# A change to a kernel

A Trainium2 kernel in raw Bass. Each change is traced through the code before it is run; then its result is given, and at the end why.

## The inputs

From the reference program:

~~~python
kernel_name = 'mk_decoder_postln_d1_seqx_r4_370b8a'
~~~

The reference program's inputs, by name, type and shape:

~~~text
x: float32 [2, 512, 1024]
ctx_4096: float32 [2, 1024, 1024]
L0_attn_w_q: float32 [1024, 4096]
L0_attn_w_k: float32 [1024, 1024]
L0_attn_w_v: float32 [1024, 1024]
L0_attn_w_o: float32 [4096, 1024]
L0_attn_w_lq: float32 [1024, 256]
L0_attn_w_lk: float32 [256, 4096]
L0_attn_w_lv: float32 [1024, 4096]
L0_attn_w_lo: float32 [4096, 1024]
L0_xattn_x1_scale: float32 [1]
L0_xattn_x1_zp: float32 [1]
L0_xattn_x2_scale: float32 [1]
L0_xattn_x2_zp: float32 [1]
L0_ffn_weight: float32 [1024, 1024]
~~~

## The kernel

This version passes the check below. Parts that the changes do not touch are left out, as marked.

~~~python
from contextlib import ExitStack
import numpy as np
import concourse.bass as bass
from concourse import mybir
ALU = mybir.AluOpType
ACT = mybir.ActivationFunctionType
F32 = mybir.dt.float32
F32R = mybir.dt.float32r
BF16 = mybir.dt.bfloat16
RMAX = bass.bass_isa.ReduceOp.max
P = 128
B, S, D = 2, 512, 1024
H, KVH, HD = 32, 8, 128
HG = H // KVH
LAT = 256
SC = 1024
FFN = 1024
KT = D // P
TT = S // P
N = 512
EPS = 1e-5
THETA = 10000.0
SCALE = 1.0 / float(np.sqrt(HD))
# ... lines 24 to 41 left out
UNITS = 8
ROPES = 2 * HG + 1
TRI = [(3, 0, 0, 512), (2, 1, 512, 384), (0, 2, 896, 128), (1, 2, 1024, 256)]
PAIR_AT = 256
# ... lines 46 to 51 stand in the diff
def distances(slots):
    last, out = {}, []
    for n, p in enumerate(positions()):
        s = slots[p]
        out.append(n - last[s] if s in last else 0)
        last[s] = n
    return out
def nth_use():
    count, out = {}, []
    for p in positions():
        s = RAW_SLOT[p]
        count[s] = count.get(s, 0) + 1
        out.append(count[s])
# ... lines 65 to 75 stand in the diff
    return b * PER_BATCH + C_LQ + g * CHUNKS + c
def program(nc, wstream, xt, x, ctxt, wf, cos, sin, mask, ident, quant, out):
    ctx = ExitStack()
    with ctx:
        def sem(name):
            return ctx.enter_context(nc.semaphore(name))
        r_dram = nc.dram_tensor("r_scratch", (2, P, TT, N), F32, kind="Internal").ap()
        q2_dram = nc.dram_tensor("q2_scratch", (2 * B * KT, P, N), BF16, kind="Internal").ap()
# ... lines 84 to 86 left out
        def sb(name, shape, dt, stack=ctx):
            return stack.enter_context(nc.sbuf_tensor(name, shape, dt))
        cos_sb, sin_sb, mask_sb = (sb(n, [P, S], F32) for n in ("cos_sb", "sin_sb", "mask_sb"))
# ... lines 90 to 95 stand in the diff
        row_abs = sb("row_abs", [P, NT], F32)
        qv = sb("qv", [P, 4], F32)
        sc = sb("sc", [P, 28], F32)
        q1_sums, q1_shift = sb("q1_sums", [P, NT], F32), sb("q1_shift", [P, NT], F32)
        stage = sb("stage", [P, N], F32)
        stage_q = sb("stage_q", [P, N], BF16)
        col_part = sb("col_part", [P, 2, N], F32)
        stage_w, piece_hi = sb("stage_w", [P, N], F32), sb("piece_hi", [P, N], F32R)
        with ExitStack() as mem:
            xT_hi, xT_lo = (sb(n, [P, KT, S], F32R, mem) for n in ("xT_hi", "xT_lo"))
            lq_hi, lq_lo = (sb(n, [P, 2, S], F32R, mem) for n in ("lq_hi", "lq_lo"))
            v_hi, v_lo = (sb(n, [P, TT, HD], F32R, mem) for n in ("v_hi", "v_lo"))
# ... lines 108 to 110 left out
            probs = sb("probs", [P, 2, SPW], F32, mem)
            pT_hi, pT_lo = (sb(n, [P, SPW], F32R, mem) for n in ("pT_hi", "pT_lo"))
            acc = sb("acc", [P, TT, D], F32, mem)
            o_hi, o_lo = (sb(n, [P, UNITS, S], F32R, mem) for n in ("o_hi", "o_lo"))
            w_raw = sb("w_raw", [P, RAW, N], F32, mem)
            w_hi, w_lo = (sb(n, [P, SPLIT, N], F32R, mem) for n in ("w_hi", "w_lo"))
            q1T = sb("q1T", [P, TT, D], BF16, mem)
        def at(kb, name, shape, dt):
            with ExitStack() as mem:
                if kb:
                    sb(f"ahead_of_{name}", [P, 256 * kb], F32, mem)
                return sb(name, shape, dt, mem)
# ... lines 123 to 128 stand in the diff
        x2T_lo = [at(96, "x2T_lo0", [P, TT, D], F32R), at(148, "x2T_lo1", [P, TT, D], F32R)]
        parked_0, parked = at(112, "parked_0", [P, D], F32), at(80, "parked", [P, TT - 1, D], F32)
        q2 = at(164, "q2", [P, KT, D], BF16)
        q1f, q1 = at(180, "q1f", [P, 2, D], F32), at(188, "q1", [P, 2, D], BF16)
        q1T_1 = at(192, "q1T_1", [P, 2, D], BF16)
        corr1 = at(196, "corr1", [P, D], F32)
        x_first = at(132, "x_first", [P, KT, S], F32)
# ... lines 136 to 148 left out
        BANK_A = [ctx.enter_context(nc.psum_tensor(f"bank_a{i}", [P, N], F32)) for i in range(4)]
        BANK_B = [ctx.enter_context(nc.psum_tensor(f"bank_b{i}", [P, N], F32)) for i in range(4)]
# ... lines 151 to 173 left out
        scores_ready = sem("scores_ready")
        scores_seen = sem("scores_seen")
        masked = sem("masked")
        exped = sem("exped")
        inverted = sem("inverted")
        normed = sem("normed")
# ... lines 180 to 185 stand in the diff
        ln_root, ln_inv, ln_done = sem("ln_root"), sem("ln_inv"), sem("ln_done")
        qv_in = sem("qv_in")
# ... lines 188 to 232 left out
        block = ctx.enter_context(nc.Block())
        @block.sync
        def _(sp):
            def load(b, g, c, pos, n):
# ... lines 237 to 242 left out
                row = chunk(0, g, c)
# ... lines 244 to 337 left out
            for half in range(2):
                part = slice(N * half, N * (half + 1))
# ... lines 340 to 343 left out
        def _(pool):
            def low(b, g, c, pos):
# ... lines 346 to 397 left out
        def _(act):
            def high(b, g, c, pos, n):
                r, s = RAW_SLOT[pos], SPLIT_SLOT[pos]
                if unused(g, c):
                    if c == C_PREV:
                        act.wait_ge(hi_done, chunk(b, g, c))
                        act.sem_inc(hi_done, C_OWN - C_PREV)
# ... lines 405 to 409 left out
                nc.scalar.activation(w_hi[:, s], w_raw[:, r], ACT.Copy).then_inc(hi_done, 1)
# ... lines 411 to 420 left out
            def split_x(b, quarter):
# ... lines 422 to 429 left out
                nc.scalar.activation(xT_hi[:, 2 * quarter:2 * quarter + 2].rearrange("p k n -> p (k n)"),
                                     x_raw[quarter % 2], ACT.Copy).then_inc(x_hi_done, 1)
            def first_high(k):
                act.wait_ge(x_first_in[k], 16)
                nc.scalar.activation(xT_hi[:, k], x_first[:, k], ACT.Copy).then_inc(first_hi_done, 1)
# ... lines 435 to 453 stand in the diff
                act.wait_ge(scalars, 1)
                nc.scalar.activation(spread[:, n:n + 1], moments[:, n, 1:2], ACT.Sqrt,
                                     bias=col(EPS_AT)).then_inc(ln_root, 1)
            def shift_piece(G, j):
                act.wait_ge(stage_in, 16 * (2 * G + j + 1))
                act.wait_ge(scalars, 1)
                nc.scalar.activation(stage[:], stage[:], ACT.Identity, bias=qv[:, 3:4],
                                     scale=col(IS2)).then_inc(affine, 1)
            def piece_high(m):
                act.wait_ge(w_clipped, m + 1)
                wait(act, wf_out, 32 * m)
                nc.scalar.activation(piece_hi[:], stage_w[:], ACT.Copy).then_inc(piece_hi_done, 1)
            def shift_x1(i):
                to = q1f_0 if i < TT else q1f
# ... lines 468 to 472 left out
                nc.scalar.activation(to[:, i % 2], acc[:, i % TT], ACT.Relu, bias=qv[:, 1:2],
                                     scale=col(IS1)).then_inc(q1_shifted, 1)
            def centre_q1(i):
                of = q1f_0 if i < TT else q1f
                to = q1_0[:, i] if i < TT else q1[:, i % 2]
# ... lines 478 to 480 left out
                nc.scalar.activation(to, of[:, i % 2], ACT.Identity, bias=col(NRZ1),
                                     accum_out=q1_sums[:, i:i + 1]).then_inc(q1_done, 1)
            def add_sums(i):
                act.wait_ge(q1_done, i + 1)
                nc.scalar.activation(q1_shift[:, i:i + 1], q1_sums[:, i:i + 1], ACT.Copy,
                                     scale=col(C3)).then_inc(sums_scaled, 1)
                act.wait_ge(sums_scaled, i + 1)
                nc.scalar.activation(acc[:, i % TT], acc[:, i % TT], ACT.Identity,
                                     bias=q1_shift[:, i:i + 1]).then_inc(sums_added, 1)
            def copy_q1T(i):
                act.wait_ge(q1T_ready, i + 1)
                bank = BANK_A[i] if i < TT else BANK_B[i % 2]
                to = q1T[:, i] if i < TT else q1T_1[:, i % 2]
                if i >= TT + 2:
                    act.wait_ge(cross_ready, 2 * TT + 2 * (i - TT - 1))
                nc.scalar.activation(to, bank[:].bitcast(BF16), ACT.Copy).then_inc(q1T_done, 1)
            def load_q2_0():
                act.wait_ge(chunk_used, PER_BATCH)
                act.wait_ge(q2_out, 16 * 2 * KVH)
                for h in range(2):
                    of = q2_dram[0:2 * KT].rearrange("(k h) p n -> h p k n", h=2)
                    act.dma_start(q2_0[h][:], of[h]).then_inc(q2_0_in[h], 16)
# ... lines 503 to 505 left out
            def load_acc(h):
                act.wait_ge(r_out, 16 * (h + 1))
                of = x[1].rearrange("p (t n) -> p t n", t=TT)
                act.dma_start(acc[:, :, N * h:N * (h + 1)], of[:, :, N * h:N * (h + 1)]).then_inc(acc_in, 16)
# ... lines 510 to 525 left out
                    load_acc((28, 30).index(c))
                if c in (26, 28):
                    store_r((26, 28).index(c))
# ... lines 529 to 534 stand in the diff
                        bank = BANK_A if late else BANK_B
                        nc.scalar.activation(lv_hi[:, t], bank[t][:], ACT.Copy).then_inc(lv_hi_done, 1)
                for c in range(CHUNKS):
                    if late and 13 <= c < 16:
# ... lines 539 to 549 stand in the diff
                        act.wait_ge(chunk_used, chunk(b, g, C_Q))
                        nc.scalar.activation(v_raw, BANK_B[1][:], ACT.Copy).then_inc(v_copied, 1)
                    if c == 7:
                        rotated_high(G, 4, keys_hi[:, 0])
                    if c == 9:
                        act.wait_ge(vT_ready, G + 1)
                        nc.scalar.activation(v_hi[:].rearrange("p t n -> p (t n)"), BANK_B[2][:],
                                             ACT.Copy).then_inc(v_hi_done, 1)
                    if c in (8, 19):
                        shift_piece(G, (8, 19).index(c))
                    if b and not tg and c < C_PREV:
# ... lines 561 to 563 left out
                    if c == C_PREV:
                        if not late:
                            latent_values_high()
# ... lines 567 to 588 stand in the diff
                        load_first(act, k)
                    for c in range(C_LQ):
                        first_high(2 * c)
# ... lines 592 to 598 left out
                for l in range(2):
                    act.wait_ge(*((chunk_used, chunk(b, 0, 0)) if l else (lq_ready, b + 1)))
                    nc.scalar.activation(lq_hi[:, l], BANK_B[l][:], ACT.Copy).then_inc(lq_hi_done, 1)
                for c in range(2, AHEAD):
                    high(b, 0, c, c, (0, chunk(b, 0, c)))
# ... lines 604 to 610 stand in the diff
                        if c in (0, 2, 4, 6):
                            split_x(b + 1, c // 2)
            def root(i, n):
                act.wait_ge(moments_ready, n + 1)
                nc.scalar.activation(spread[:, i:i + 1], moments[:, i, 1:2], ACT.Sqrt,
                                     bias=col(EPS_AT)).then_inc(roots_ready, 1)
            def apply_layernorm(i):
# ... lines 618 to 620 left out
                nc.scalar.activation(tile(i), tile(i), ACT.Identity, bias=shift[:, i:i + 1],
                                     scale=spread[:, i:i + 1]).then_inc(x2_done, 1)
            def x2T_high(i):
                for half in range(2):
                    act.wait_ge(x2T_ready, 2 * i + half + 1)
                    nc.scalar.activation(x2T_hi[i // TT][:, i % TT, N * half:N * (half + 1)],
                                         BANK_B[2 * (i % 2) + half][:], ACT.Copy).then_inc(x2T_hi_done, 1)
            def park(t):
                act.wait_ge(ffn_ready, 2 * t + 2)
                for half in range(2):
                    nc.scalar.activation(product_of(t)[:, N * half:N * (half + 1)],
                                         BANK_A[2 * (t % 2) + half][:], ACT.Copy).then_inc(ffn_parked, 1)
# ... lines 633 to 688 left out
        def _(dve):
            def rotate(G, i, bank, ready):
# ... lines 691 to 694 left out
                nc.vector.tensor_tensor(a, bank[:], cos_sb[:], ALU.mult)
                nc.vector.tensor_tensor(r[0:64], bank[64:128], sin_sb[64:128], ALU.mult)
                nc.vector.tensor_tensor(r[64:128], bank[0:64], sin_sb[0:64], ALU.mult).then_inc(rope_read, 1)
                dve.wait_ge(rope_read, ROPES * G + i + 1)
                nc.vector.tensor_tensor(a, a, r, ALU.add).then_inc(rope_sum, 1)
# ... lines 700 to 714 stand in the diff
                dve.wait_ge(inverted, UNITS * G + u + 1)
                for i, (_, _, at, w) in enumerate(TRI):
# ... lines 717 to 731 stand in the diff
                for t in range(TT):
                    dve.wait_ge(*bank_done(part_ready, p, t, used))
# ... lines 734 to 736 left out
                    nc.vector.tensor_tensor(where, BANK_A[t][:], where, ALU.add).then_inc(added, 1)
            def quantise_piece(b, G, j):
# ... lines 739 to 744 left out
                nc.vector.tensor_scalar(stage_q[:], stage[:], ROUND, col(RZ2), ALU.add,
                                        ALU.subtract).then_inc(q2_done, 1)
# ... lines 747 to 760 left out
            def round_x1(i):
                at_i = (q1f_0 if i < TT else q1f)[:, i % 2]
                dve.wait_ge(q1_shifted, i + 1)
                nc.vector.tensor_scalar(at_i, at_i, QMAX, ROUND, ALU.min, ALU.add).then_inc(q1_rounded, 1)
            def cross_residual(t, half):
# ... lines 766 to 769 left out
                nc.vector.scalar_tensor_tensor(out=where, in0=BANK_A[t][:], scalar=col(S12), in1=where,
                                               op0=ALU.mult, op1=ALU.add).then_inc(cross_summed, 1)
# ... lines 772 to 783 left out
            def layernorm_of_x1(b, t):
# ... lines 785 to 788 left out
                nc.vector.tensor_scalar(acc[:, t], acc[:, t], moments[:, n, 0:1], spread[:, n:n + 1],
                                        ALU.subtract, ALU.mult).then_inc(ln_done, 1)
# ... lines 791 to 823 left out
            def group(b, g, first):
                G = g + KVH * b
                p = 4 * KVH * b + 4 * g - 2
                tiles = [(BANK_A[h], bank_done(lk_ready, G, h, chunk(b, g, C_KV)), keys_hi[:, 1 + h], keys_lo[:, 1 + h])
                         for h in range(HG)]
                tiles += [(BANK_B[0], (kv_ready, G + 1), keys_hi[:, 0], keys_lo[:, 0])]
                tiles += [(BANK_A[h], bank_done(q_ready, G, h, chunk(b, g, C_LV)), q_hi[:, h], q_lo[:, h]) for h in range(HG)]
                for i in range(ROPES):
# ... lines 832 to 838 stand in the diff
                        rotated_low(G, i, hi, lo)
                        if first and b == 0:
                            scalar_work()
                        dve.wait_ge(v_hi_done, G + 1)
                        nc.vector.tensor_tensor(v_lo[:].rearrange("p t n -> p (t n)"), BANK_B[2][:],
                                                v_hi[:].bitcast(F32).rearrange("p t n -> p (t n)"),
                                                ALU.subtract).then_inc(v_lo_done, 1)
# ... lines 846 to 860 left out
                def latent_values_low():
                    for t in range(TT):
                        dve.wait_ge(lv_hi_done, TT * G + t + 1)
                        bank = BANK_A if late else BANK_B
                        nc.vector.tensor_tensor(lv_lo[:, t], bank[t][:], lv_hi[:, t].bitcast(F32),
# ... lines 866 to 897 stand in the diff
                nc.vector.tensor_tensor(xT_lo[:, k].rearrange("p k n -> p (k n)"), x_raw[quarter % 2],
                                        xT_hi[:, k].bitcast(F32).rearrange("p k n -> p (k n)"),
                                        ALU.subtract).then_inc(x_lo_done, 1)
# ... lines 901 to 904 left out
            def correct(b, half):
                corr = corr1 if b else corr0
                dve.wait_ge(colsum_ready, 2 * b + half + 1)
                nc.vector.tensor_scalar(corr[:, N * half:N * (half + 1)], BANK_B[2 + half][:], col(C1), col(C2),
                                        ALU.mult, ALU.add).then_inc(corr_done, 1)
            def first_low(c):
                r, s = RAW_SLOT[LQ_POS + c], SPLIT_SLOT[LQ_POS + c]
                dve.wait_ge(hi_done, c + 1)
                nc.vector.tensor_tensor(w_lo[:, s], w_raw[:, r], w_hi[:, s].bitcast(F32),
                                        ALU.subtract).then_inc(lo_done, 1)
            for b in range(B):
                if b == 0:
                    for k in range(KT):
                        dve.wait_ge(first_hi_done, k + 1)
                        nc.vector.tensor_tensor(xT_lo[:, k], x_first[:, k], xT_hi[:, k].bitcast(F32),
                                                ALU.subtract).then_inc(first_lo_done, 1)
                        if k % 2:
                            first_low(k // 2)
                for l in range(2):
                    dve.wait_ge(lq_hi_done, 2 * b + l + 1)
                    nc.vector.tensor_tensor(lq_lo[:, l], BANK_B[l][:], lq_hi[:, l].bitcast(F32),
                                            ALU.subtract).then_inc(lq_lo_done, 1)
# ... lines 927 to 931 left out
                    layernorm_of_x1(0, 0)
                    layernorm_of_x1(0, 1)
# ... lines 934 to 940 stand in the diff
                    x_low(b + 1, 0)
                    x_low(b + 1, 1)
# ... lines 943 to 953 left out
            def layernorm(i, n, done):
                dve.wait_ge(roots_ready, n + 1)
                link(nc.vector.reciprocal(spread[:, i:i + 1], spread[:, i:i + 1]))
                nc.vector.tensor_scalar(tile(i), tile(i), moments[:, i, 0:1], spread[:, i:i + 1],
                                        ALU.subtract, ALU.mult).then_inc(done, 1)
# ... lines 959 to 967 left out
            def x2T_low(i):
                for half in range(2):
                    dve.wait_ge(x2T_hi_done, 2 * i + half + 1)
                    part = slice(N * half, N * (half + 1))
                    nc.vector.tensor_tensor(x2T_lo[i // TT][:, i % TT, part], BANK_B[2 * (i % 2) + half][:],
                                            x2T_hi[i // TT][:, i % TT, part].bitcast(F32),
                                            ALU.subtract).then_inc(x2T_lo_done, 1)
# ... lines 975 to 1066 left out
            for half in range(2):
                where = tile(i)[:, N * half:N * (half + 1)]
                nc.vector.tensor_scalar(where, where, moments[:, i, 0:1], spread[:, i:i + 1],
                                        ALU.subtract, ALU.mult).then_inc(y_done, 1)
        @block.tensor
        def _(pe):
            def product(dst, still, move, start, stop):
                nc.tensor.matmul(dst, still[0], move[0], start=start, stop=False)
                nc.tensor.matmul(dst, still[0], move[1], start=False, stop=False)
                return nc.tensor.matmul(dst, still[1], move[0], start=False, stop=stop)
# ... lines 1077 to 1081 left out
            def scores(G, u, first, late):
                h, latent = unit(u, first)
# ... lines 1084 to 1095 stand in the diff
                    if u == 0 and late:
                        pe.wait_ge(*((rope_read, ROPES * G + HG + 1), (v_copied, G + 1), (v_lo_done, G + 1))[bank])
                    elif u == 0:
                        pe.wait_ge(lv_lo_done, TT * G + bank + 1)
                    if qt:
                        keys = keys_hi[:, of, 0:w], keys_lo[:, of, 0:w]
                        to = BANK_B[bank][:, col:col + w]
                    elif first:
                        keys = keys_hi[:, of, 0:P], keys_lo[:, of, 0:P]
                        to = BANK_B[bank][:, PAIR_AT + P * (u % 2):PAIR_AT + P * (u % 2) + P]
                    else:
# ... lines 1107 to 1127 stand in the diff
                pe.wait_ge(pT_lo_done, 3 * (UNITS * G + u + 1))
                if u == (HG if late else 0):
                    pe.wait_ge(lv_lo_done, TT * G + TT)
                if u == 0:
# ... lines 1132 to 1144 stand in the diff
            def output(b, g, c, pos, i, p, base, free):
                half, u = i // 4, i % 4
                split(b, g, c)
                for t in range(TT):
                    if u == 0:
                        pe.wait_ge(*(free(t) if half == 0 else (added, 4 * p + t + 1)))
                    o = o_hi[:, base + u, P * t:P * (t + 1)], o_lo[:, base + u, P * t:P * (t + 1)]
# ... lines 1152 to 1161 left out
            def transpose_q1(i):
                pe.wait_ge(q1_done, i + 1)
                bank = BANK_A[i] if i < TT else BANK_B[i % 2]
                of = q1_0[:, i] if i < TT else q1[:, i % 2]
# ... lines 1166 to 1182 left out
            def group(b, g, first):
# ... lines 1184 to 1202 left out
                for c in range(4):
                    split(b, g, C_KV + c)
                    for k in (2 * c, 2 * c + 1):
                        at = 2 * HD * (k % 2)
# ... lines 1207 to 1263 left out
                else:
                    for k in range(KT):
                        latent_values(k, range(TT), BANK_B)
# ... lines 1267 to 1276 stand in the diff
                    if first and b:
                        free = lambda t: (cross_summed, TT + t + 1)
                    output(b, g, C_OWN + i, C_OWN + i, i, p + 2, 0, free)
                def part(slot):
# ... lines 1281 to 1286 left out
                    if late:
                        if slot in LATE_VALUES:
                            latent_values(LATE_VALUES[slot], range(TT), BANK_A)
                        if slot == max(LATE_VALUES):
                            nc.tensor.drain().then_inc(chunk_used, C_OWN - C_PREV)
# ... lines 1292 to 1296 left out
                if first and not late:
                    nc.tensor.drain().then_inc(chunk_used, C_OWN - C_PREV)
                part(0)
                scores(G, 0, first, late)
                part(1)
                scores(G, 1, first, late)
# ... lines 1303 to 1309 stand in the diff
                        scores(G, u + 2, first, late)
                    if u < UNITS - 1:
                        values(G, u, first, late)
            def last_output(b, i):
                p = 4 * KVH * (b + 1) - 2
                output(b, KVH, i, TAIL_POS + i, i, p, 4, lambda t: (added, 4 * (p - 1) + t + 1))
            def latent_queries_first(c):
                n = chunk(0, 0, c - C_LQ) + 1
                steps = [(part, k, l) for part in range(3) for k in (2 * c, 2 * c + 1) for l in range(2)]
                if c == C_LQ - 1:
                    steps.sort(key=lambda a: a[2])
                for part, k, l in steps:
                    if part == 0:
# ... lines 1323 to 1328 left out
                    at = LAT * (k % 2) + P * l
# ... lines 1330 to 1335 left out
            for b in range(B):
                for c in range(C_LQ):
# ... lines 1338 to 1342 left out
                    pairs = [(k, l) for k in (2 * c, 2 * c + 1) for l in range(2)]
                    for k, l in sorted(pairs, key=lambda a: a[1]) if c == C_LQ - 1 else pairs:
                        at = LAT * (k % 2) + P * l
# ... lines 1346 to 1349 left out
                if b:
                    pe.wait_ge(added, 4 * 4 * KVH * b)
                    pe.wait_ge(pT_lo_done, 3 * UNITS * KVH * b)
# ... lines 1353 to 1356 left out
                    group(b, g, False)
                for i in range(C_TAIL // 2):
# ... lines 1359 to 1364 stand in the diff
                        last_output(b, i)
            def transpose_x2(i):
# ... lines 1367 to 1388 left out
            def ffn(i, half):
# ... lines 1390 to 1399 left out
                part = slice(N * half, N * (half + 1))
# ... lines 1401 to 1495 left out
~~~

## The check

Each version is built for the chip and then run in the instruction-level simulator with its race detector on. The run must end, and the outputs must be finite and agree with the reference within bounds. A version can fail by a data race, a semaphore race, a deadlock, NaN or inf, wrong values, a read of memory that it has not written, or a refusal by the build. The simulator fills memory that was never written with NaN and refuses most reads of bytes that still belong to an earlier tile. The race detector takes semaphore waits and drains, with what follows from them, as order. Queue order serves between TensorE's matmuls and transposes, except in the row-tile case below; on another engine it does not order a compute instruction's write after an earlier compute instruction's read, whatever the distance. It also counts as data races, when nothing orders them, two engines on one PSUM bank and 32-partition quadrant, reads included; two matmuls from different row tiles of one tiling mode into one bank and quadrant; and two Pool instructions in which different Q7 cores both read or both write the same 16 partitions, the cores being counted from each operand's start partition. A wait on an engine's compute instruction covers its earlier compute instructions. Most reads of SBUF or PSUM bytes last written under another tensor's name are refused, padding included.

## Change 1, to the kernel above

~~~diff
--- before.py
+++ after.py
@@ -46,6 +46,9 @@
 PT = [(0, 0, 0, 512), (1, 1, 512, 384), (3, 1, 896, 128), (2, 2, 1024, 256)]
 SPW = 1280
 PT_BANKS = [(0, 0, 512), (1, 512, 512), (2, 1024, 256)]
+LAST = 2000
+PT_A = [(0, 0, 0, 0, 512), (1, 1, 0, 512, 384), (2, 2, 0, LAST, 256), (3, 2, 256, LAST + 256, 128)]
+PT_B = [(0, 0, 0, 0, 512), (1, 1, 0, 512, 384), (3, 2, 0, LAST + 384, 128), (2, 2, 128, LAST + 512, 256)]
 def positions():
     one = [LQ_POS + c for c in range(C_LQ)] + list(range(CHUNKS)) * KVH + [TAIL_POS + c for c in range(C_TAIL)]
     return one * B
@@ -65,11 +68,22 @@
     return out
 RAW_BACK, SPLIT_BACK, RAW_USE = distances(RAW_SLOT), distances(SPLIT_SLOT), nth_use()
 RAW_PER_GROUP = [RAW_SLOT.count(s) for s in range(RAW)]
-def scores_made(G, u, i):
-    pairs = UNITS // 2 * G + u // 2
-    return 7 * pairs + ((5, 6, 7, 7)[i] if u % 2 else (1, 2, 4, 4)[i])
+def scores_made(G, u, i, first=False):
+    if first:
+        return 28 * G + 7 * (u // 2) + ((5, 6, 7, 7)[i] if u % 2 else (1, 2, 4, 4)[i])
+    return 28 * G + 14 * (u // 4) + (0, 4, 8, 11)[u % 4] + ((1, 2, 0, 3)[i] if u % 4 >= 2 else (1, 2, 4, 4)[i])
 def unit(u, first):
-    return (u % HG, u // HG) if first else (u // 2, u % 2)
+    return (u % HG, u // HG) if first else (2 * (u // 4) + u % 2, u % 4 // 2)
+def masked_before(G, u, first):
+    return 4 * UNITS * G + (4 * u if first else 16 * (u // 4) + (0, 5, 10, 13)[u % 4])
+def pT_places(u, first):
+    if first or u % 4 >= 2:
+        return [(kt, bank, at - N * bank, at, w) for kt, bank, at, w in PT]
+    return (PT_A, PT_B)[u % 2]
+def pT_pieces(u, first):
+    if first or u % 4 >= 2:
+        return PT_BANKS
+    return [(0, 0, 512), (1, 512, 384), (2, LAST + 384 * (u % 2), 384)]
 def unused(g, c):
     return isinstance(g, int) and g == 0 and C_PREV <= c < C_OWN
 def chunk(b, g, c):
@@ -90,6 +104,7 @@
         ident_sb = sb("ident_sb", [P, P], F32)
         ones, ident_b = sb("ones", [P, P], F32), sb("ident_b", [P, P], BF16)
         row_min, row_sum, row_inv = (sb(n, [P, 2, TT], F32) for n in ("row_min", "row_sum", "row_inv"))
+        first_min = sb("first_min", [P, 2], F32)
         stats = sb("stats", [P, NT, 2, 6], F32)
         moments = sb("moments", [P, NT, 2], F32)
         spread, shift = sb("spread", [P, NT], F32), sb("shift", [P, NT], F32)
@@ -123,6 +138,12 @@
         corr0 = at(106, "corr0", [P, D], F32)
         q1_0, q1f_0 = at(132, "q1_0", [P, TT, D], BF16), at(148, "q1f_0", [P, 2, D], F32)
         q2_0 = at(140, "q2_0a", [P, KT, N], BF16), at(156, "q2_0b", [P, KT, N], BF16)
+        first_scores, last_out = at(196, "first_scores", [P, 2, P], F32), at(197, "last_out", [P, 2, P], F32)
+        last_hi, last_lo = at(198, "last_hi", [P, 768], F32R), at(201, "last_lo", [P, 768], F32R)
+        def pT_part(at, w):
+            if at >= LAST:
+                return last_hi[:, at - LAST:at - LAST + w], last_lo[:, at - LAST:at - LAST + w]
+            return pT_hi[:, at:at + w], pT_lo[:, at:at + w]
         wf_hi, wf_lo = at(0, "wf_hi", [P, KT, FFN], F32R), at(32, "wf_lo", [P, KT, FFN], F32R)
         xs = at(64, "xs", [P, TT, D], F32)
         x2T_hi = [at(80, "x2T_hi0", [P, TT, D], F32R), at(132, "x2T_hi1", [P, TT, D], F32R)]
@@ -180,6 +201,7 @@
         pT_ready = sem("pT_ready")
         pT_hi_done, pT_lo_done = sem("pT_hi_done"), sem("pT_lo_done")
         o_ready, o_hi_done, o_lo_done = sem("o_ready"), sem("o_hi_done"), sem("o_lo_done")
+        last_summed, last_hi_done, last_lo_done = sem("last_summed"), sem("last_hi_done"), sem("last_lo_done")
         part_ready = sem("part_ready")
         added = sem("added")
         ln_stats, ln_moments = sem("ln_stats"), sem("ln_moments")
@@ -435,19 +457,31 @@
             def rotated_high(G, i, hi):
                 act.wait_ge(rope_sum, ROPES * G + i + 1)
                 nc.scalar.activation(hi, rope_a[i % 2], ACT.Copy).then_inc(rope_hi, 1)
-            def exponentials(G, u):
-                for i, (_, _, at, w) in enumerate(TRI):
-                    act.wait_ge(masked, 4 * (UNITS * G + u) + i + 1)
-                    part = probs[:, u % 2, at:at + w]
-                    nc.scalar.activation(part, part, ACT.Exp, bias=row_min[:, u % 2, i:i + 1], scale=-1.0,
+            def exponentials(G, u, first):
+                before, latent = masked_before(G, u, first), not first and u % 4 >= 2
+                for i, (qt, _, at, w) in enumerate(TRI):
+                    part, low = probs[:, u % 2, at:at + w], row_min[:, u % 2, i:i + 1]
+                    of = part
+                    if latent and qt == 0:
+                        of, low = first_scores[:, u % 2], first_min[:, u % 2:u % 2 + 1]
+                    else:
+                        act.wait_ge(masked, before + (min(i, 2) if latent else i) + 1)
+                    nc.scalar.activation(part, of, ACT.Exp, bias=low, scale=-1.0,
                                          accum_out=row_sum[:, u % 2, i:i + 1]).then_inc(exped, 1)
-            def pT_high(G, u):
-                for i, (bank, at, w) in enumerate(PT_BANKS):
+            def pT_high(G, u, first):
+                for i, (bank, at, w) in enumerate(pT_pieces(u, first)):
                     act.wait_ge(pT_ready, 3 * (UNITS * G + u) + i + 1)
-                    nc.scalar.activation(pT_hi[:, at:at + w], BANK_B[bank][:, 0:w], ACT.Copy).then_inc(pT_hi_done, 1)
-            def o_high(G, u):
+                    nc.scalar.activation(pT_part(at, w)[0], BANK_B[bank][:, 0:w], ACT.Copy).then_inc(pT_hi_done, 1)
+            def o_high(G, u, first):
                 act.wait_ge(o_ready, UNITS * G + u + 1)
-                nc.scalar.activation(o_hi[:, u], BANK_B[3][:], ACT.Copy).then_inc(o_hi_done, 1)
+                w = N
+                if not first and u % 4 < 2:
+                    w = N - P
+                    nc.scalar.activation(last_out[:, u % 2], BANK_B[3][:, w:N], ACT.Copy)
+                nc.scalar.activation(o_hi[:, u, 0:w], BANK_B[3][:, 0:w], ACT.Copy).then_inc(o_hi_done, 1)
+            def last_high(G, j):
+                act.wait_ge(last_summed, 2 * G + j + 1)
+                nc.scalar.activation(o_hi[:, 4 * j:4 * j + 2, N - P:N], last_out[:], ACT.Copy).then_inc(last_hi_done, 1)
             def root_of_x1(b, t):
                 n = TT * b + t
                 act.wait_ge(ln_moments, n + 1)
@@ -529,6 +563,7 @@
             def group(b, g, tg):
                 G = g + KVH * b
                 late = b == 0 and not tg
+                first = not tg
                 def latent_values_high():
                     for t in range(TT):
                         act.wait_ge(*bank_done(lv_ready, G, t, chunk(b, g, C_PREV)))
@@ -539,11 +574,11 @@
                         for h in ((0, 1), (2,), (3,))[c - 13]:
                             rotated_high(G, HG + 1 + h, q_hi[:, h])
                     if late and c == C_OWN - AHEAD:
-                        pT_high(G, 1)
+                        pT_high(G, 1, first)
                         latent_values_high()
                     high_ahead(b, g, c, tg)
                     if c == 1 and tg:
-                        o_high(G - 1, UNITS - 1)
+                        o_high(G - 1, UNITS - 1, False)
                     if 2 <= c < 6:
                         rotated_high(G, c - 2, keys_hi[:, c - 1])
                     if c == 6:
@@ -567,22 +602,26 @@
                         if b and not tg:
                             crossed(c)
                             act.wait_ge(corr_added, TT)
-                        exponentials(G, 0)
+                        exponentials(G, 0, first)
                     if c == C_PREV + 1:
-                        exponentials(G, 1)
+                        exponentials(G, 1, first)
                     if c > C_PREV + 1:
                         u = (c - C_PREV - 2) // 2
                         if c % 2 == 0:
                             if not (late and u == 1):
-                                pT_high(G, u)
+                                pT_high(G, u, first)
+                            if not first and u % 4 == 2:
+                                last_high(G, u // 4)
                         else:
-                            exponentials(G, u + 2) if u + 2 < UNITS else None
-                            o_high(G, u)
+                            exponentials(G, u + 2, first) if u + 2 < UNITS else None
+                            o_high(G, u, first)
                         if b and not tg:
                             crossed(c)
                     if b and c in (12, 29):
                         piece_high(2 * g + (12, 29).index(c))
-                pT_high(G, UNITS - 1)
+                pT_high(G, UNITS - 1, first)
+                if first:
+                    act.sem_inc(last_hi_done, 2)
             for b in range(B):
                 if b == 0:
                     for k in range(1, KT, 2):
@@ -604,7 +643,7 @@
                 group(b, 0, 0)
                 with act.Fori(1, KVH) as g:
                     group(b, g, 1)
-                o_high(KVH * (b + 1) - 1, UNITS - 1)
+                o_high(KVH * (b + 1) - 1, UNITS - 1, False)
                 if b + 1 < B:
                     for c in range(C_TAIL):
                         high_ahead(b, KVH, c, KVH)
@@ -700,15 +739,23 @@
             def rotated_low(G, i, hi, lo):
                 dve.wait_ge(rope_hi, ROPES * G + i + 1)
                 nc.vector.tensor_tensor(lo, rope_a[i % 2], hi.bitcast(F32), ALU.subtract).then_inc(rope_lo, 1)
-            def mask_scores(G, u):
+            def mask_scores(G, u, first):
+                def block(to, of, w, low):
+                    nc.vector.tensor_tensor_reduce(
+                        out=to, in0=of, in1=mask_sb[:, N - w:N], scale=-SCALE, scalar=3.4e38, op0=ALU.add,
+                        op1=ALU.min, accum_out=low).then_inc(masked, 1)
                 for i, (qt, bank, at, w) in enumerate(TRI):
-                    col = at - N * bank if qt else PAIR_AT + P * (u % 2)
-                    dve.wait_ge(scores_ready, scores_made(G, u, i))
+                    if qt == 0 and not first and u % 4 >= 2:
+                        continue
+                    col = at - N * bank
+                    if qt == 0:
+                        col = PAIR_AT + P * (u % 2) if first else PAIR_AT
+                    dve.wait_ge(scores_ready, scores_made(G, u, i, first))
                     dve.sem_inc(scores_seen, 1)
-                    nc.vector.tensor_tensor_reduce(
-                        out=probs[:, u % 2, at:at + w], in0=BANK_B[bank][:, col:col + w],
-                        in1=mask_sb[:, N - w:N], scale=-SCALE, scalar=3.4e38, op0=ALU.add, op1=ALU.min,
-                        accum_out=row_min[:, u % 2, i:i + 1]).then_inc(masked, 1)
+                    block(probs[:, u % 2, at:at + w], BANK_B[bank][:, col:col + w], w, row_min[:, u % 2, i:i + 1])
+                if not first and u % 4 < 2:
+                    block(first_scores[:, u % 2], BANK_B[2][:, PAIR_AT + P:PAIR_AT + 2 * P], P,
+                          first_min[:, u % 2:u % 2 + 1])
             def normalise(G, u):
                 dve.wait_ge(exped, 4 * (UNITS * G + u + 1))
                 nc.vector.reciprocal(row_inv[:, u % 2], row_sum[:, u % 2]).then_inc(inverted, 1)
@@ -717,15 +764,26 @@
                     part = probs[:, u % 2, at:at + w]
                     nc.vector.tensor_scalar(part, part, row_inv[:, u % 2, i:i + 1], None,
                                             ALU.mult).then_inc(normed, 1)
-            def pT_low(G, u):
-                for i, (bank, at, w) in enumerate(PT_BANKS):
+            def pT_low(G, u, first):
+                for i, (bank, at, w) in enumerate(pT_pieces(u, first)):
+                    hi, lo = pT_part(at, w)
                     dve.wait_ge(pT_hi_done, 3 * (UNITS * G + u) + i + 1)
-                    nc.vector.tensor_tensor(pT_lo[:, at:at + w], BANK_B[bank][:, 0:w],
-                                            pT_hi[:, at:at + w].bitcast(F32), ALU.subtract).then_inc(pT_lo_done, 1)
-            def o_low(G, u):
+                    nc.vector.tensor_tensor(lo, BANK_B[bank][:, 0:w], hi.bitcast(F32),
+                                            ALU.subtract).then_inc(pT_lo_done, 1)
+            def o_low(G, u, first):
                 dve.wait_ge(o_hi_done, UNITS * G + u + 1)
-                nc.vector.tensor_tensor(o_lo[:, u], BANK_B[3][:], o_hi[:, u].bitcast(F32),
+                w = N if first or u % 4 >= 2 else N - P
+                nc.vector.tensor_tensor(o_lo[:, u, 0:w], BANK_B[3][:, 0:w], o_hi[:, u, 0:w].bitcast(F32),
                                         ALU.subtract).then_inc(o_lo_done, 1)
+            def last_sum(G):
+                both = last_out[:].rearrange("p a n -> p (a n)")
+                nc.vector.tensor_tensor(both, BANK_B[2][:, PAIR_AT:PAIR_AT + 2 * P], both,
+                                        ALU.add).then_inc(last_summed, 1)
+            def last_low(G, j):
+                dve.wait_ge(last_hi_done, 2 * G + j + 1)
+                nc.vector.tensor_tensor(o_lo[:, 4 * j:4 * j + 2, N - P:N], last_out[:],
+                                        o_hi[:, 4 * j:4 * j + 2, N - P:N].bitcast(F32),
+                                        ALU.subtract).then_inc(last_lo_done, 1)
             def add_part(b, p, half, used, first):
                 if first:
                     dve.wait_ge(acc_in, 16 * (b + 1 + (half if b else 0)))
@@ -832,7 +890,7 @@
                     bank, ready, hi, lo = tiles[i]
                     rotate(G, i, bank, ready)
                     if i == 1 and not first:
-                        o_low(G - 1, UNITS - 1)
+                        o_low(G - 1, UNITS - 1, False)
                     if i not in (0, HG + 1):
                         rotated_low(G, i - 1, *tiles[i - 1][2:])
                     if i == HG:
@@ -866,32 +924,40 @@
                                                 ALU.subtract).then_inc(lv_lo_done, 1)
                 if not late:
                     latent_values_low()
-                mask_scores(G, 0)
+                mask_scores(G, 0, first)
                 normalise(G, 0)
-                mask_scores(G, 1)
+                mask_scores(G, 1, first)
                 quantise_piece(b, G, 1)
                 for u in range(UNITS):
                     if u < 2 and first and b:
                         for t in range(TT):
                             cross_residual(t, u)
-                    pT_low(G, u)
+                    pT_low(G, u, first)
                     if u + 1 < UNITS:
                         normalise(G, u + 1)
+                    if not first and u % 4 == 2:
+                        last_low(G, u // 4)
                     if u in (0, 2) and not first:
                         add_part(b, p + u // 2, u // 2, chunk(b, g, C_PREV + 4 + 2 * u), False)
                     if u in (4, 6):
                         add_part(b, p + u // 2, u // 2 - 2, chunk(b, g, C_PREV + 4 + 2 * u), first)
                     if u + 2 < UNITS:
-                        mask_scores(G, u + 2)
+                        mask_scores(G, u + 2, first)
                     if late and u == 1:
                         latent_values_low()
                     if u + 1 < UNITS:
-                        o_low(G, u)
+                        o_low(G, u, first)
+                    if not first and u % 4 == 1:
+                        last_sum(G)
                     if u < 2 and first and b:
                         for t in range(TT):
                             half_stats_of_r(t, u)
                     if u == 1:
                         weight_piece(b, g, 1)
+                if first:
+                    dve.sem_inc(last_summed, 2)
+                    dve.wait_ge(last_hi_done, 2 * G + 2)
+                    dve.sem_inc(last_lo_done, 2)
             def x_low(b, quarter):
                 dve.wait_ge(x_hi_done, quarter + 1)
                 k = slice(2 * quarter, 2 * quarter + 2)
@@ -934,7 +1000,7 @@
                 group(b, 0, True)
                 with dve.Fori(1, KVH) as g:
                     group(b, g, False)
-                o_low(KVH * (b + 1) - 1, UNITS - 1)
+                o_low(KVH * (b + 1) - 1, UNITS - 1, False)
                 if b + 1 < B:
                     p = 4 * KVH * (b + 1) - 2
                     add_part(b, p, 0, chunk(b, KVH, 4), False)
@@ -1084,12 +1150,12 @@
                 if u == 0:
                     pe.wait_ge(rope_lo, ROPES * G + ROPES)
                 elif u == 1:
-                    pe.wait_ge(masked, 4 * (UNITS * G + 1))
+                    pe.wait_ge(masked, masked_before(G, 1, first))
                 else:
                     pe.wait_ge(pT_lo_done, 3 * (UNITS * G + u - 1))
                 of = (1 + h) * latent
                 for qt, bank, at, w in TRI:
-                    if u % 2 and qt == 0 and not first:
+                    if latent and qt == 0 and not first:
                         continue
                     q = q_hi[:, h, P * qt:P * qt + P], q_lo[:, h, P * qt:P * qt + P]
                     col = at - N * bank
@@ -1107,21 +1173,22 @@
                         keys = keys_hi[:, 0:h + 2:h + 1, 0:P], keys_lo[:, 0:h + 2:h + 1, 0:P]
                         to = BANK_B[bank][:, PAIR_AT:PAIR_AT + 2 * P].rearrange("p (a n) -> p a n", a=2)
                     last = product(to, q, keys, True, True)
-                    if qt or u % 2 == 0:
+                    if qt or u % 2 == 0 or not first:
                         last.then_inc(scores_ready, 1)
-            def transposes(G, u):
+            def transposes(G, u, first):
                 if u + 1 < UNITS:
-                    pe.wait_ge(masked, 4 * (UNITS * G + u + 2))
+                    pe.wait_ge(masked, masked_before(G, u + 2, first))
                 else:
                     pe.wait_ge(pT_lo_done, 3 * (UNITS * G + u))
                 pe.wait_ge(normed, 4 * (UNITS * G + u + 1))
                 row = {qt: at for qt, _, at, _ in TRI}
-                for kt, bank, at, _ in PT:
+                places = pT_places(u, first)
+                for n, (kt, bank, col, _, _) in enumerate(places):
                     for qt in range(kt, TT):
-                        src, dst = row[qt] + P * kt, at - N * bank + P * (qt - kt)
+                        src, dst = row[qt] + P * kt, col + P * (qt - kt)
                         last = nc.tensor.transpose(BANK_B[bank][:, dst:dst + P], probs[:, u % 2, src:src + P],
                                                    ident_sb[:])
-                    if kt != 1:
+                    if n + 1 == TT or places[n + 1][1] != bank:
                         last.then_inc(pT_ready, 1)
             def values(G, u, first, late):
                 h, latent = unit(u, first)
@@ -1132,13 +1199,18 @@
                     pe.wait_ge(v_lo_done, G + 1)
                 else:
                     pe.wait_ge(o_lo_done, UNITS * G + u)
-                for kt, _, at, w in sorted(PT):
+                plain = not first and not latent
+                for kt, _, _, at, w in sorted(pT_places(u, first)):
                     if not latent:
                         v = v_hi[:, kt], v_lo[:, kt]
                     else:
                         v = lv_hi[:, kt, HD * h:HD * (h + 1)], lv_lo[:, kt, HD * h:HD * (h + 1)]
-                    p = pT_hi[:, at:at + w], pT_lo[:, at:at + w]
-                    last = product(BANK_B[3][:, P * kt:N], v, p, kt == 0, kt == TT - 1)
+                    if plain and kt == TT - 1:
+                        if u % 2:
+                            last = product(BANK_B[2][:, PAIR_AT:PAIR_AT + 2 * P], v, pT_part(LAST + 256, 256), True, True)
+                        continue
+                    last = product(BANK_B[3][:, P * kt:N], v, pT_part(at, w), kt == 0,
+                                   kt == TT - (2 if plain else 1))
                 last.then_inc(o_ready, 1)
             def split(b, g, c):
                 pe.wait_ge(lo_done, chunk(b, g, c) + 1)
@@ -1267,10 +1339,13 @@
                 def prev(i):
                     if i == 0:
                         pe.wait_ge(o_lo_done, UNITS * G)
+                        pe.wait_ge(last_lo_done, 2 * G)
                     output(b, g, C_PREV + i, C_PREV + i, i, p, 4, queries_out)
                 def own(i):
                     if i < 4:
                         pe.wait_ge(o_lo_done, UNITS * G + i + 1)
+                    if i == 0 and not first:
+                        pe.wait_ge(last_lo_done, 2 * G + 1)
                     free = queries_out if first else (lambda t: (added, 4 * (p + 1) + t + 1))
                     if late:
                         free = lambda t: (lv_lo_done, TT * G + t + 1)
@@ -1303,7 +1378,7 @@
                 for u in range(UNITS):
                     if u < UNITS - 1:
                         part(2 * u + 2)
-                    transposes(G, u)
+                    transposes(G, u, first)
                     if u < UNITS - 1:
                         part(2 * u + 3)
                     if u + 2 < UNITS:
@@ -1359,6 +1434,8 @@
                     if i == 1:
                         values(KVH * (b + 1) - 1, UNITS - 1, False, False)
                     pe.wait_ge(o_lo_done, UNITS * KVH * (b + 1) - (3 - i))
+                    if i == 0:
+                        pe.wait_ge(last_lo_done, 2 * KVH * (b + 1))
                     last_output(b, i)
                 if b + 1 < B:
                     for i in range(C_TAIL // 2, C_TAIL):
~~~

### Trace

1. Hunks in order.
- New tables `LAST`, `PT_A`, `PT_B`.
- `scores_made` and `unit` are reordered for non-first groups. `masked_before`, `pT_places` and `pT_pieces` are new.
- New `first_min` [P,2].
- New aliased buffers `first_scores` (196), `last_out` (197), `last_hi` (198), `last_lo` (201), and `pT_part`.
- New semaphores `last_summed`, `last_hi_done`, `last_lo_done`.
- ACT: `exponentials`, `pT_high`, `o_high` change and `last_high` is new. The group passes `first` and bumps `last_hi_done`.
- DVE: `mask_scores` gains a fifth block. `pT_low` and `o_low` change, `last_sum` and `last_low` are new, and the first group bumps semaphores.
- PE: `scores`, `transposes`, `values` change, with a new product into `BANK_B[2][:, 256:512]`. `prev`, `own` and the tail wait on `last_lo_done`.

2. Unit order, non-first group. u=0..7 gives (h, latent) = (0,0),(1,0),(0,1),(1,1),(2,0),(3,0),(2,1),(3,1). The slots `o_hi[:, u]` now hold other heads. The weight order that `output` pairs with them comes from the host lines, which are left out.

3. `scores_ready`. Plain units increment 4 times and latent units skip qt=0 and increment 3 times. That gives offsets 0, 4, 8, 11, 14 per four units and 28 per group, matching `scores_made`. A first group gives 4+3 per pair, also 28. For latent units TRI index 2 is skipped, so indices 0, 1, 3 wait for 1, 2, 3. For plain units index 2 waits for 4, which covers the qt=1 product into the same bank 2. Does `scores_seen` change? It falls from 32 to 28 increments per non-first group. No printed line waits on it.

4. `masked`. Plain units increment 5 times and latent units 3 times, which gives 0, 5, 10, 13, 16 and 32 per group, as `masked_before` says. `masked_before(G, 8, False)` = 32G+32, the wait in `transposes` for u=6. The latent exponentials wait for +1, +2 and, for i=3, `min(3,2)+1` = +3. The read of `first_scores[:, 0]` at u=2 follows the wait for 32G+11, above the fifth block of u=0 at 32G+5. The overwrite at u=4 by DVE follows `normalise(G, 3)` with `exped` at 4(8G+4), which covers the reads at u=2 and u=3.

5. `pT_ready`. `PT_A` has banks 0,1,2,2 and `PT` has 0,1,1,2. Both increment three times, so the 3-per-unit counts hold. In `last_hi`, u=0 puts kt2 at 0:256 and kt3 at 256:384. u=1 puts kt3 at 384:512 and kt2 at 512:768. `pT_part(LAST + 256, 256)` is therefore kt3 of both heads, which share `v_hi[:, 3]`. The shapes agree, at 768 columns.

6. Space and names. `first_scores` occupies 196-197 KiB, `last_out` 197-198, `last_hi` 198-201 and `last_lo` 201-204, all counted from the base of `at`. `corr1` occupies 196-200 KiB, the same bytes as the first three. The top of the `at` buffers grows from 200 to 204 KiB, and the base cannot be summed because lines are left out. When `corr1` is written and read is also left out. The new buffers are used only in non-first groups, and each is written under its own name before it is read.

7. `last_out`. ACT writes `last_out[:, u % 2]` with no increment, but the following copy increments `o_hi_done` and covers it. `last_sum` follows `o_low(G, 1)`, which waits on `o_hi_done` at 8G+2. That chain also carries `o_ready`, whose last instruction for u=1 is the bank-2 product. `last_high` waits on `last_summed` and `last_low` waits on `last_hi_done`. The rewrite at u=4 by `o_high` follows `o_ready(4)`. That follows `pe.wait_ge(o_lo_done, 8G+4)`, which is `o_low(G, 3)`, issued on DVE after `last_low(G, 0)`, so the rewrite is covered.

8. PE writes into bank 2 around `values(G, 1)`. The PE order is `transposes(1)`, `scores(3)`, `values(1)`, `transposes(2)`. Unit 3 is latent, so `scores(3)` writes only bank 2 columns 0:256 (qt=1, at 1024). `values(1)` then writes bank 2 columns 256:512. Its waits are `pT_lo_done` 3(8G+2) and `o_lo_done` 8G+1.
- The DVE order is: trip u=0 runs `pT_low(0)`, `normalise(1)`, `mask_scores(2)`, `o_low(0)`. Trip u=1 runs `pT_low(1)`, `normalise(2)`, `mask_scores(3)`, `o_low(1)`, `last_sum`.
- The latest DVE instruction that those waits cover is `pT_low(1)`.
- `mask_scores(G, 3)` comes after it and reads `BANK_B[2][:, 0:256]` once `scores_ready` reaches +14, with no wait on `o_ready`.
- Both the PE write and the DVE read follow `scores(3)`, and nothing printed orders one against the other.
- The columns are disjoint, but the bank and all four quadrants are the same. The Trainium skill, page "PSUM — Partial Sum Buffer", states that different addresses in one bank and quadrant still collide, and the check counts this as a race.
- Before the change `values` wrote only bank 3, so no wait guarded this pair.

9. The read by `last_sum`. It reads bank 2 columns 256:512 on DVE after `o_low(1)`. `transposes(2)` waits on `masked` at `masked_before(G, 4)` = 32G+16, which is `mask_scores(3)`, and on `normed` for u=2. Both are issued before `last_sum`. `transposes(2)` uses `PT` and writes kt2 into bank 2 columns 0:256. Nothing waits on `last_summed` on PE, so this write is unordered against the read. This is a second bank conflict, reached just after the first.

10. `last_*` counts. The first group adds 2 to each semaphore, so each holds 2 per group. `prev(0)` waits for 2G. `own(0)` waits for 2G+1, which `last_low(G, 0)` gives at DVE trip u=2. Its position depends on `part`, which is left out. The tail waits for 2·8(b+1), which is reached. `dve.sem_inc(last_summed, 2)` has no waiter in a first group. It precedes the next group's increments in the DVE stream. `act.sem_inc(last_hi_done, 2)` meets the wait for 2G+2 with a single jump.

11. Values and operands. For plain units bank 3 accumulates kt 0..2 with start on kt 0 and stop on kt 2. The kt3 part is added through `last_sum`, so columns 384:512 are complete. The bank-2 product uses `start=True`, and no other accumulation group is open in that bank at that point in PE order. Each DVE instruction has a single PSUM input.

12. Weighing. The counts close in steps 3-5 and 10. The unordered pair in step 8 rests on printed waits and occurs at G=1, u=1 whatever the schedule. The pair in step 9 follows it. A build refusal for space would come earlier, but step 6 cannot establish one. The forecast is a data race on `BANK_B[2]`, between the PE write in `values(G, 1)` and the DVE read in `mask_scores(G, 3)`.

Verdict before the run: it fails with a data race (chance of passing: 6 in 100).

### Result

The version failed with a data race.

~~~text
PsumBankConflict: PSUM bank conflict (core 0): DVE READ(bank_b2) and the earlier PE WRITE(bank_b2) both use PSUM bank 6, partitions 0-31, and nothing orders them: the earlier instruction is PE instruction #1107 and engine DVE is only synchronized with PE instructions through #1095.
Prior Instruction I-8074 :  PE Matmult out=[dt.float32@bank_b2_set+256:[[512, 128], [1, 256]]] in=[dt.float32r@last_hi_set+256:[[768, 128], [1, 256]], dt.float32r@v_lo_set+384:[[512, 128], [1, 128]]] start_tensor_calc=False stop_tensor_calc=True tile_size=(128, 128) tile_position=(0, 0)  update:S[o_ready]++1
Current Instruction I-4721 : DVE TENSOR_TENSOR_REDUCE_ADD_MIN out=[dt.float32@probs_set+2304:[[2560, 128], [1, 256]], dt.float32@row_min_set+7:[[8, 128], [1, 1]]] in=[dt.float32@bank_b2_set:[[512, 128], [1, 256]], dt.float32@mask_sb_set+256:[[512, 128], [1, 256]], 340000000000000000000000000000000000000, -0.08838834764831843] isa_opcode=174 verify=True op_name=TENSOR_TENSOR_REDUCE_ADD_MIN rd1_en=True subdim=0 shape=CustomDveShape.TTSS imm2=0.0 row=1 perf_max=0 stateful=False 
~~~

## Trying a fix

Steps 8 and 9 found it. PE #1107 (I-8074, `o_ready`) is `values(G, 1)` writing `bank_b2+256`; I-4721 is `mask_scores(G, 3)` reading columns 0:256, with DVE synchronised only through #1095. PE must wait on `masked` there, and on `last_summed` before `transposes(G, 2)`; units 5 to 7 likewise.

~~~diff
--- before.py
+++ after.py
@@ -1182,4 +1182,6 @@
                     pe.wait_ge(pT_lo_done, 3 * (UNITS * G + u))
                 pe.wait_ge(normed, 4 * (UNITS * G + u + 1))
+                if not first and u % 4 == 2:
+                    pe.wait_ge(last_summed, 2 * G + u // 4 + 1)
                 row = {qt: at for qt, _, at, _ in TRI}
                 places = pT_places(u, first)
@@ -1208,4 +1210,5 @@
                     if plain and kt == TT - 1:
                         if u % 2:
+                            pe.wait_ge(masked, masked_before(G, u + 3, first))
                             last = product(BANK_B[2][:, PAIR_AT:PAIR_AT + 2 * P], v, pT_part(LAST + 256, 256), True, True)
                         continue
~~~

The `masked` waits, 32G+16 and 32G+32, put the product after `mask_scores` of units 3 and 7, whose scores PE has already issued. The `last_summed` waits, 2G+1 and 2G+2, need only `values` of units 1 and 5, also issued earlier, so neither wait closes a cycle in the printed code. Remaining risks are the left-out `part` schedule, `corr1` sharing bytes with the new buffers, and host weight order. A pass is likelier than not. Chance of passing: 80 in 100.

The patched version passed the check.

The pass confirms the two orders together, for the simulator only, since the patched version was not run on a chip; neither wait was tested alone. "PE must wait on `masked` there" is too strong: the DVE read could wait for the product instead. The patch cures the fault and keeps the change. It gives up overlap of the product with `mask_scores`, and holds the bank 0 and 1 transposes although `last_sum` reads bank 2.

## Why change 1 failed

Two engines on one PSUM bank and quadrant need an order even at disjoint columns. The rule comes from the Trainium skill, "PSUM — Partial Sum Buffer", and the check applies it to reads and writes alike. Before the change the read of `mask_scores` was safe, because `values` wrote only `BANK_B[3]` and the next `transposes` waited on `masked`.

By that page a chip is harmed when the accesses overlap: `PSUM_COLLISION` and mostly wrong reads (not run).

The trace in hindsight. Steps 8 and 9 decided it and hold: step 8 named the reported pair with the right columns and waits. Step 6 is loose about `corr1`: `corr1` ends at 200 KiB, so it shares only the first two of the three KiB of `last_hi`, not all the bytes of the first three buffers.

The build accepted the kernel, which settles the space doubt of steps 6 and 12. Steps 2, 6 and 10 rested on left-out lines: the weight order, the lifetime of `corr1`, and the place of `own(0)` in `part`. The patched version leaves the unit order, the addresses and the `last_lo_done` waits as they were, so its pass closes those doubts, for the simulator only.

The conflict of step 9 was never reported by a run, and `part` before `transposes(G, 2)` is left out. The patched version guards that pair with `last_summed`. The message does not name the G=1 of step 12, and its operands fit units 5 and 7 as well as units 1 and 3.

To carry over. When a change sends a matmul into spare columns of a PSUM bank that already holds other results, list every DVE and ACT access to that bank and quadrant around the new write. Find the wait or drain that orders each one against the write, directly or through a chain, because disjoint columns give no protection.
